# A change to a kernel

A Trainium2 kernel in raw Bass. Each change is traced through the code before it is run; then its result is given, and at the end why.

## The inputs

The reference program's inputs, by name, type and shape:

~~~text
x: float32 [8, 128, 512]
itok_B_3_7: int32 [8]
itok_Bx16_0_63: int32 [8, 16]
itok_B_207_1644: int32 [8]
L0_cond_weight: float32 [8, 512, 512]
L0_attn_wq: float32 [512, 512]
L0_attn_wk: float32 [512, 128]
L0_attn_wv: float32 [512, 128]
L0_attn_wo: float32 [512, 512]
L0_cond2_Wq: float32 [4096, 512]
L0_cond2_Wk: float32 [1024, 512]
L0_cond2_Wv: float32 [1024, 512]
L0_cond2_Wo: float32 [512, 4096]
L0_cond2_q_norm_w: float32 [128]
L0_cond2_k_norm_w: float32 [128]
L0_cond2_k_cache: float32 [64, 32, 8, 128]
L0_cond2_v_cache: float32 [64, 32, 8, 128]
L0_ffn_gate: float32 [8, 16]
L0_ffn_kernel: float32 [512, 512]
L0_ffn_bias: float32 [512]
L0_ffn_lora_A: float32 [16, 32, 512]
L0_ffn_lora_B: float32 [16, 512, 32]
L0_ffn_lora_A_shared: float32 [32, 512]
L0_ffn_lora_B_shared: float32 [512, 32]
~~~

## The kernel

This version passes the check below. Parts that the changes do not touch are left out, as marked.

~~~python
from contextlib import ExitStack
import numpy as np
import concourse.bass as bass
from concourse import mybir
F32 = mybir.dt.float32
R32 = mybir.dt.float32r
BF16 = mybir.dt.bfloat16
I32 = mybir.dt.int32
ALU = mybir.AluOpType
ACT = mybir.ActivationFunctionType
AX = mybir.AxisListType
P = 128
B = 8
D = 512
C = D // P
H1, KV1, HD1 = 32, 8, 16
R1 = H1 // KV1
QKV1 = (H1 + 2 * KV1) * HD1
SCALE1 = HD1 ** -0.5
STEPS = B * KV1
# ... lines 21 to 32 left out
PR1 = KV1 // 2
QCOLS = H1 * HD1
# ... lines 35 to 43 left out
def build_program(nc, I, out):
    ctx = ExitStack()
    with ctx:
# ... lines 47 to 56 left out
        pair = [ctx.enter_context(nc.psum_tensor(f"pair{i}", [P, 2, 512], F32)) for i in range(2)]
        b0, b1, b2, b3 = (pair[0][:, 0, :], pair[0][:, 1, :], pair[1][:, 0, :], pair[1][:, 1, :])
        b4, b5, b6, b7 = (t[:, :] for t in bank)
        xT_h = sb("xT_h", [P, C, B * P], R32)
        xT_l = sb("xT_l", [P, C, B * P], R32)
# ... lines 62 to 69 left out
        lw_raw = s1("lw_raw", [P, C, D])
        lw_h, lw_l = s1("lw_h", [P, C, D], R32), s1("lw_l", [P, C, D], R32)
# ... lines 72 to 74 left out
        wo_raw = sb("wo_raw", [P, R1, D], F32, raw)
# ... lines 76 to 86 left out
        xr = s1("xr", [P, C, P])
        tok_sb = s1("tok_sb", [P, D])
        k_sb = s1("k_sb", [P, KV1 * HD1])
# ... lines 90 to 93 left out
        vp = [s1(f"vp{k}", [P, KV1, 2 * HD1]) for k in range(3)]
        nm1 = [s1(f"nm1_{k}", [P, 4]) for k in range(3)]
        sum1 = [s1(f"sum1_{k}", [P, R1, KV1]) for k in range(2)]
# ... lines 97 to 161 left out
        def ev(name):
            if name not in sem_of:
                sem_of[name] = sem(name)
            return sem_of[name]
        def since(e, name, n):
            if n >= 1:
                e.wait_ge(ev(name), n)
        def f32(ap):
            return ap.bitcast(F32)
        def flat(ap):
            return ap.rearrange("p a b -> p (a b)")
# ... lines 173 to 180 stand in the diff
        def transposed1(e, n):
            e.wait_ge(ev("dv_t1"), n + 1 - steps_evicted_by_act(n + 1))
            since(e, "ac_t1", steps_evicted_by_act(n + 1))
        def phase1_done(e):
            e.wait_ge(ev("dv_x1T"), B)
            e.wait_ge(ev("ac_x1T"), B)
            e.wait_ge(ev("st_x1"), 16 * B)
# ... lines 188 to 196 left out
        def sync_program(e):
            lora_regs = [e.alloc_register(f"lora_id{k}") for k in range(B)]
            page_regs = [e.alloc_register(f"page{k}") for k in range(PAGES_ROW)]
            def load_ids():
                e.dma_start(ids[:, :], I["lora_ids"]).then_inc(ev("ld_ids"), 16)
            def load_x_t(b):
                since(e, "x_split", b)
                e.dma_start(xr[:, :, :], I["x_t"][:, :, token_cols(b)]).then_inc(ev("ld_xr"), 16)
            def load_lora_weight(b):
                if b == 0:
                    e.wait_ge(ev("ld_ids"), 16)
                    e.load(lora_regs, ids[0:1, :])
                if b == 1:
                    e.wait_ge(ev("dv_lw0"), C)
                since(e, "lw_split", b - 1)
                w = e.snap(lora_regs[b], min_val=0, max_val=7)
                if b == 0:
                    for c in range(C):
                        e.dma_start(lw_raw[:, c, :], I["lora_w"][bass.ds(w, 1), :, c, :].rearrange("a p n -> (a p) n"))\
                            .then_inc(ev(f"ld_lw0_{c}"), 16)
                else:
                    e.dma_start(lw_raw[:, :, :], I["lora_w"][bass.ds(w, 1), :, :, :].rearrange("a p c n -> (a p) c n"))\
                        .then_inc(ev("ld_lw"), 16)
            def load_weights1():
                for c in range(C):
                    e.dma_start(w_raw[:, c, :], I["w_qkv1"][:, c, :]).then_inc(ev(f"ld_wa_{c}"), 16)
            def load_lora_factor(m):
                since(e, "pe_leff", m - 1)
                src, half = I[("lora_a", "lora_b")[m // 2]], m % 2
                e.dma_start(la[m % 2], src[:, LH * half:LH * (half + 1)]).then_inc(ev(f"ld_la{m % 2}"), 16)
            def load_gate():
                e.wait_ge(ev("dv_gate0"), 1)
                for j in range(GJ):
                    e.dma_start(gate_bd[N_LORA * j:N_LORA * (j + 1), B * j:B * (j + 1)],
                                I["gate_t"]).then_inc(ev("ld_gate"), 16)
            def store_lora_factor(m):
                dst, half = (aeff_dram, beff_dram)[m // 2], m % 2
                e.wait_ge(ev("dv_leff"), m + 1)
                for k in range(2):
                    e.dma_start(dst.rearrange("j b n -> (j b) n")[:, LH * half + 512 * k:LH * half + 512 * (k + 1)],
                                leff[64 * k:64 * (k + 1), :]).then_inc(ev("st_leff"), 16)
            def store_table(n):
                e.wait_ge(ev("po_tabn"), 2 * (n + 1))
                e.dma_start(tabs_dram[:, :, HD2 * n:HD2 * (n + 1)].rearrange("b p d -> p b d"),
                            tab).then_inc(ev("st_tab"), 16)
            def store_x1(b):
                e.wait_ge(ev("dv_x1"), b + 1)
                e.dma_start(x1_dram[b, :, :], x1[:, :]).then_inc(ev("st_x1"), 16)
            def load_x(b):
                since(e, "dv_x1", b - 1)
                e.dma_start(x_in[b % 2][:, :], I["x"][b, :, :]).then_inc(ev(f"ld_x{b % 2}"), 16)
            def store_kT(b):
                since(e, f"ld_qk{b % 2}", 192 * (b // 2))
                e.wait_ge(ev("dv_kT"), b + 1)
                for part, src in enumerate((qkT_h, qkT_l)):
                    e.dma_start(qk_dram[b % 2, part, :, QCOLS:], f32(src[:, QCOLS:])).then_inc(ev("st_kT"), 16)
            def load_kT(b):
                e.wait_ge(ev("st_kT"), 32 * (b + 1))
                e.wait_ge(ev("dv_zero"), 4)
                since(e, "pe_s1", 8 * (b - 1))
                for half in range(2):
                    for n, part in enumerate((0, 1, 0)):
                        row = 64 * half + HD1 * n
                        src = qk_dram[b % 2, part, :, QCOLS:].rearrange("(r a d) t -> a d r t", a=2, d=HD1)
                        e.dma_start(f32(kbd[b % 2][row:row + HD1, :, half, :]), src[half, :, :, :])\
                            .then_inc(ev(f"ld_qk{b % 2}"), 16)
            def store_qT(b, part):
                e.wait_ge(ev(("ac_qT", "dv_qT")[part]), b + 1)
                e.dma_start(qk_dram[b % 2, part, :, 0:QCOLS], f32((qkT_h, qkT_l)[part][:, 0:QCOLS]))\
                    .then_inc(ev(f"st_qT{part}"), 16)
            def load_qT(b, part):
                e.wait_ge(ev(f"st_qT{part}"), 16 * (b + 1))
                for half in range(2):
                    for n in ((0, 1), (2,))[part]:
                        row = 64 * half + HD1 * n
                        src = qk_dram[b % 2, part, :, 0:QCOLS].rearrange("(a r d) n -> a d r n", a=2, d=HD1)
                        e.dma_start(f32(qst[b % 2][row:row + HD1, :, :]), src[half, :, :, :])\
                            .then_inc(ev(f"ld_qk{b % 2}"), 16)
            def load_cache(i):
# ... lines 276 to 290 left out
                for k in range(PAGES_ROW):
                    page = e.snap(page_regs[k], min_val=0, max_val=PAGES - 1)
                    j, c = k % (P // PAGE), k // (P // PAGE)
                    e.dma_start(kv[i % 2][PAGE * j:PAGE * (j + 1), c, :],
                                I["kv_cache"][g, bass.ds(page, 1), :, :].rearrange("a p n -> (a p) n"))\
                        .then_inc(ev(f"ld_kv{i % 2}"), 16)
            def load_weight(g, c, kind):
# ... lines 298 to 301 left out
                e.dma_start((wst, wost)[kind][:, :], (I["w_qkv2"], I["w_o2"])[kind][g, :, c, :])\
                    .then_inc(ev(f"ld_wg{kind}"), 16)
            def load_ffn():
# ... lines 305 to 314 left out
                e.dma_start(a_sh[:, :, :], I["a_shared"]).then_inc(ev("ld_f"), 16)
            def load_ffn_kernel(c):
                since(e, "po_kern", c)
                e.dma_start(kst[:, :], I["ffn_kernel"][:, c, :]).then_inc(ev("ld_kern"), 16)
            def load_ffn_b():
# ... lines 320 to 325 left out
                for b in range(B):
                    e.dma_start(b_eff[RANK:2 * RANK, b, :], I["b_shared"]).then_inc(ev("ld_b"), 16)
                    e.dma_start(b_eff[2 * RANK:2 * RANK + 1, b, :], I["bias"]).then_inc(ev("ld_b"), 16)
            def load_x1(b):
                if b == 0:
                    e.wait_ge(ev("dv_k_rope"), 2 * GROUPS)
                since(e, "dv_y", b - 1)
                e.dma_start(x1_in[b % 2][:, :], x1_dram[b, :, :]).then_inc(ev(f"ld_x1_{b % 2}"), 16)
            def store_y(b):
                e.wait_ge(ev("dv_y"), b + 1)
                e.dma_start(out[b, :, :], y[b % 2][:, :]).then_inc(ev(f"st_y{b % 2}"), 16)
            load_ids()
# ... lines 338 to 355 stand in the diff
            e.dma_start(inv_freq[:, :], I["inv_freq"].partition_broadcast(P)).then_inc(ev("ld_small"), 16)
            e.dma_start(qw[:, :], I["q_norm_w"].partition_broadcast(P)).then_inc(ev("ld_small"), 16)
# ... lines 358 to 388 stand in the diff
                if n == STEPS - 5:
                    load_cache(0)
            phase1_done(e)
            load_cache(1)
            for i in range(GROUPS):
                if i + 2 < GROUPS:
                    load_cache(i + 2)
# ... lines 396 to 415 left out
        def pool_program(e):
# ... lines 417 to 435 left out
            def split_wo1():
                e.wait_ge(ev("ld_wo"), 16)
                e.tensor_copy(wo_h[:, :, :], wo_raw[:, :, :]).then_inc(ev("po_wo1"), 1)
                e.wait_ge(ev("po_wo1"), 1)
                e.tensor_tensor(wo_l[:, :, :], wo_raw[:, :, :], f32(wo_h[:, :, :]), ALU.subtract)\
                    .then_inc(ev("po_wo1"), 1)
            def split_lora_weight(b):
                cols = token_cols(b)
                e.wait_ge(ev("dv_lw"), b)
                since(e, "pe_cond", b)
                e.tensor_tensor(lw_l[:, :, :], lw_raw[:, :, :], f32(lw_h[:, :, :]), ALU.subtract)\
                    .then_inc(ev("lw_split"), 1)
                e.wait_ge(ev("dv_xh"), b + 1)
                e.tensor_tensor(xT_l[:, :, cols], xr[:, :, :], f32(xT_h[:, :, cols]), ALU.subtract)\
                    .then_inc(ev("x_split"), 1)
            def inverse_rows(b):
                e.wait_ge(ev("dv_inv1"), b + 1)
                since(e, "dv_on", b)
                e.tensor_copy(inv_rows[:, :, :], inv1[:, :, :].broadcast_to([P, H1, HD1])).then_inc(ev("po_inv"), 1)
            def oT_low(b):
                e.wait_ge(ev("ac_oT"), b + 1)
                since(e, "pe_wo1", b)
                e.tensor_tensor(oT_l[:, :], on[:, :], f32(oT_h[:, :]), ALU.subtract).then_inc(ev("po_oT"), 1)
            def masks():
                e.wait_ge(ev("ld_small"), 64)
                e.wait_ge(ev("po_iota"), 2)
                link(e.tensor_copy(lens[:, :], lens_i[:, :]), "tab")
                link(e.tensor_scalar(out=pos[:, :], in0=lens[:, :], scalar1=tok_no[:, 0:1], scalar2=None,
                                     op0=ALU.add), "tab")
                for b in range(B):
                    e.tensor_scalar(out=key_mask[:, b, 0:CACHED], in0=key_no, scalar1=lens[:, b:b + 1],
                                    scalar2=MASKED, op0=ALU.is_ge, op1=ALU.mult).then_inc(ev("po_mask"), 1)
            def angles():
                link(e.tensor_tensor(ang, pos[:, :].unsqueeze(2).broadcast_to([P, B, HALF]),
                                     inv_freq[:, :].unsqueeze(1).broadcast_to([P, B, HALF]), ALU.mult), "tab")
                link(e.tensor_scalar(out=turns, in0=ang, scalar1=float(1 / (2 * np.pi)),
                                     scalar2=MAGIC_ROUND, op0=ALU.mult, op1=ALU.add), "tab")
                link(e.tensor_scalar(out=turns, in0=turns, scalar1=-MAGIC_ROUND, scalar2=None, op0=ALU.add), "tab")
                for part in TWO_PI_PARTS:
                    link(e.tensor_scalar(out=cos, in0=turns, scalar1=-part, scalar2=None, op0=ALU.mult), "tab")
                    link(e.tensor_tensor(ang, ang, cos, ALU.add), "tab")
                e.tensor_scalar(out=ang, in0=ang, scalar1=PI_SAFE, scalar2=-PI_SAFE,
                                op0=ALU.min, op1=ALU.max).then_inc(ev("po_ang"), 1)
            def table(n):
# ... lines 480 to 487 left out
                for half in range(2):
                    f = cos if t == 0 else (ang, sin)[half]
                    part = half if t == 0 else 1 - half
                    e.tensor_tensor(tab[:, :, HALF * half:HALF * (half + 1)], f,
                                    w[:, HALF * part:HALF * (part + 1)].unsqueeze(1).broadcast_to([P, B, HALF]),
                                    ALU.mult).then_inc(ev("po_tabn"), 1)
            def split_weight(g, c, kind):
# ... lines 495 to 497 left out
                e.tensor_tensor(lo[:, c, :], raw[:, :], f32(hi[:, c, :]), ALU.subtract).then_inc(ev(f"po_wg{kind}"), 1)
# ... lines 499 to 527 left out
            def split_v(i):
                e.wait_ge(ev("dv_vh"), i + 1)
                e.tensor_tensor(V_l[:, :, :], kv[i % 2][:, :, HD2:], f32(V_h[:, :, :]), ALU.subtract)\
# ... lines 531 to 535 left out
            def split_ffn_kernel(c):
                e.wait_ge(ev("dv_kern"), c + 1)
                e.tensor_tensor(kern_l[:, c, :], kst[:, :], f32(kern_h[:, c, :]), ALU.subtract)\
                    .then_inc(ev("po_kern"), 1)
            def split_ffn_a(n):
                r = slice(2 * n, 2 * n + 2)
                e.wait_ge(ev("dv_ah"), n + 1)
# ... lines 543 to 567 stand in the diff
                if n == STEPS + 4:
                    newton(0, (0,))
                    rope(0)
                    newton(0, (1, 2))
            phase1_done(e)
            split_v(0)
            for i in range(GROUPS):
# ... lines 575 to 591 left out
        def vector_program(e):
# ... lines 593 to 604 left out
            def x_high(b):
                e.wait_ge(ev("ld_xr"), 16 * (b + 1))
                e.tensor_copy(xT_h[:, :, token_cols(b)], xr[:, :, :]).then_inc(ev("dv_xh"), 1)
            def first_split():
                cols = token_cols(0)
                x_high(0)
                e.wait_ge(ev("dv_xh"), 1)
                e.tensor_tensor(xT_l[:, :, cols], xr[:, :, :], f32(xT_h[:, :, cols]), ALU.subtract)\
                    .then_inc(ev("x_split"), 1)
                for c in range(C):
                    e.wait_ge(ev("ac_lw0"), c + 1)
                    e.tensor_tensor(lw_l[:, c, :], lw_raw[:, c, :], f32(lw_h[:, c, :]), ALU.subtract)\
                        .then_inc(ev("dv_lw0"), 1)
            def weights1_low():
                for c in range(C):
                    e.wait_ge(ev("ac_wa"), c + 1)
                    e.tensor_tensor(wa_l[:, c, :], w_raw[:, c, :], f32(wa_h[:, c, :]), ALU.subtract)\
                        .then_inc(ev("dv_wa"), 1)
            def lora_weight_high(b):
                e.wait_ge(ev("ld_lw"), 16 * b)
# ... lines 625 to 630 stand in the diff
                e.tensor_copy(leff, b2).then_inc(ev("dv_leff"), 1)
            def hT_low(b):
                since(e, "pe_q1", b)
                e.wait_ge(ev("ac_hT"), b + 1)
                e.tensor_tensor(flat(hT_l[:, :, :]), b1, f32(flat(hT_h[:, :, :])), ALU.subtract).then_inc(ev("dv_hT"), 1)
            def kT_low(b):
                since(e, "st_kT", 32 * b)
                e.wait_ge(ev("ac_kT"), b + 1)
                e.tensor_tensor(qkT_l[:, QCOLS:], b1[:, 0:P], f32(qkT_h[:, QCOLS:]), ALU.subtract).then_inc(ev("dv_kT"), 1)
            def qT_low(b):
                since(e, "st_qT1", 16 * b)
                e.wait_ge(ev("ac_qT"), b + 1)
                e.tensor_tensor(qkT_l[:, 0:QCOLS], b1, f32(qkT_h[:, 0:QCOLS]), ALU.subtract).then_inc(ev("dv_qT"), 1)
# ... lines 644 to 662 left out
            def o1_norm(b):
                e.wait_ge(ev("pe_pv1"), 2 * (b + 1))
                e.wait_ge(ev("ac_invT"), b + 1)
                since(e, "po_oT", b)
                if b == 0:
                    e.wait_ge(ev("po_wo1"), 2)
                e.tensor_tensor(on[:, :], b3, invT[:, :], ALU.mult).then_inc(ev("dv_on"), 1)
            def residual1(b):
# ... lines 671 to 674 left out
                e.tensor_tensor(x1[:, :], b2, x_in[b % 2][:, :], ALU.add).then_inc(ev("dv_x1"), 1)
            def x1T_low(b):
                e.wait_ge(ev("ac_x1T"), b + 1)
                cols = token_cols(b)
                e.tensor_tensor(xT_l[:, :, cols], b2.rearrange("p (c t) -> p c t", c=C), f32(xT_h[:, :, cols]),
                                ALU.subtract).then_inc(ev("dv_x1T"), 1)
# ... lines 681 to 685 left out
            def new_v_low(i):
                e.wait_ge(ev("ac_vn"), i + 1)
                e.tensor_tensor(VN_l[i % 2][:, :], b5[:, HD2:2 * HD2], f32(VN_h[i % 2][:, :]), ALU.subtract)\
# ... lines 689 to 702 left out
            def rope(i, part):
# ... lines 704 to 706 left out
                tq = t[:, part, :].rearrange("p (o a d) -> p o a d", o=1, a=2).broadcast_to([P, R2, 2, HALF])
                tk = t[:, 2 + part, :].rearrange("p (a d) -> p a d", a=2)
                if part == 0:
# ... lines 710 to 724 left out
            def cached_kT_low(i):
                e.wait_ge(ev("ac_kt"), i + 1)
                e.tensor_tensor(KT_l[:, 0:CACHED], b0, f32(KT_h[:, 0:CACHED]), ALU.subtract).then_inc(ev("dv_kt"), 1)
            def q2T_low(i):
                e.wait_ge(ev("ac_qt"), i + 1)
                e.tensor_tensor(QT_l[:, :], b1, f32(QT_h[:, :]), ALU.subtract).then_inc(ev("dv_qt"), 1)
            def new_kT_low(i):
                e.wait_ge(ev("ac_ktn"), i + 1)
                e.tensor_tensor(KT_l[:, CACHED:], b4[:, 0:P], f32(KT_h[:, CACHED:]), ALU.subtract)\
# ... lines 734 to 754 left out
            def pT2_low(i, c):
                n = KC * i + c
                e.wait_ge(ev("ac_pt"), n + 1)
                e.tensor_tensor(PT_l[n % 3][:, :], (b6, b7, b2)[n % 3], f32(PT_h[n % 3][:, :]), ALU.subtract)\
                    .then_inc(ev("dv_pt"), 1)
            def o2_low(i):
                e.wait_ge(ev("ac_o"), i + 1)
                e.tensor_tensor(OT_l[:, :], b5, f32(OT_h[:, :]), ALU.subtract).then_inc(ev("dv_o"), 1)
# ... lines 763 to 781 left out
            def ffn_T_low(b):
                k = b % 2
                e.wait_ge(ev("ac_fT"), b + 1)
                e.tensor_tensor(flat(oT3_l[k][:, :, :]), (b0, b1)[k], f32(flat(oT3_h[k][:, :, :])), ALU.subtract)\
                    .then_inc(ev("dv_fT"), 1)
            def ffn_out(b):
                k = b % 2
                e.wait_ge(ev("pe_out"), b + 1)
                e.wait_ge(ev(f"ld_x1_{k}"), 16 * (b // 2 + 1))
                since(e, f"st_y{k}", 16 * (b // 2))
                e.tensor_tensor(y[k][:, :], (b2, b3)[k], x1_in[k][:, :], ALU.add).then_inc(ev("dv_y"), 1)
            zeros()
# ... lines 794 to 823 stand in the diff
                    pT1_out(n - STEP_LAG)
                if s == 0 and 0 <= b - 1 < B:
                    inverse1(b - 1)
                if n in FACTORS_AT:
                    lora_factor(1 + FACTORS_AT.index(n))
                k = n - (8 * (B - 2) + 2) - 2
                if 0 <= k < 2 * C:
                    split_weight(0, k // 2, k % 2)
                if n == STEPS + 4:
# ... lines 833 to 836 left out
                if n == STEPS + 7:
# ... lines 838 to 894 left out
        def scalar_program(e):
            def first_split():
                for c in range(C):
                    e.wait_ge(ev(f"ld_lw0_{c}"), 16)
                    e.activation(lw_h[:, c, :], lw_raw[:, c, :], ACT.Copy).then_inc(ev("ac_lw0"), 1)
# ... lines 900 to 903 left out
            def h1(b):
                e.wait_ge(ev("pe_cond"), b + 1)
                since(e, "pe_qT", b)
                e.activation(tok_sb[:, :], b0, ACT.Copy).then_inc(ev("ac_h"), 1)
            def hT_high(b):
                since(e, "pe_q1", b)
# ... lines 910 to 916 stand in the diff
                since(e, "pe_pv1", 2 * (b - 2))
                e.wait_ge(ev("dv_vzero"), 3)
                dst = vp[b % 3][:, :, :].rearrange("p (q a) (w d) -> p q a w d", a=2, w=2)
                for half in range(2):
                    e.activation(dst[:, :, half, half, :],
                                 v.rearrange("p (q a d) -> p q a d", a=2, d=HD1)[:, :, half, :], ACT.Copy)\
                        .then_inc(ev("ac_kv1"), 1)
            def q1_out(b):
                e.wait_ge(ev("pe_q1"), b + 1)
                since(e, "pe_hT", b + 1)
                e.activation(tok_sb[:, :], b0, ACT.Copy).then_inc(ev("ac_q1"), 1)
            def kT_high(b):
                since(e, "st_kT", 32 * b)
                e.wait_ge(ev("pe_kT"), b + 1)
                e.activation(qkT_h[:, QCOLS:], b1[:, 0:P], ACT.Copy).then_inc(ev("ac_kT"), 1)
            def qT_high(b):
                since(e, "st_qT0", 16 * b)
                e.wait_ge(ev("pe_qT"), b + 1)
                e.activation(qkT_h[:, 0:QCOLS], b1, ACT.Copy).then_inc(ev("ac_qT"), 1)
# ... lines 936 to 949 left out
            def invT_out(b):
                e.wait_ge(ev("pe_invT"), b + 1)
                since(e, "dv_on", b)
                e.activation(invT[:, :], b2, ACT.Copy).then_inc(ev("ac_invT"), 1)
# ... lines 954 to 957 left out
            def x1T_high(b):
                e.wait_ge(ev("pe_x1T"), b + 1)
                e.wait_ge(ev("pe_cond"), b + 1)
                e.activation(xT_h[:, :, token_cols(b)], b2.rearrange("p (c t) -> p c t", c=C), ACT.Copy)\
                    .then_inc(ev("ac_x1T"), 1)
# ... lines 963 to 977 left out
            def cached_kT_high(i):
                e.wait_ge(ev("pe_tk"), i + 1)
                since(e, "pe_s2", 4 * i)
                e.activation(KT_h[:, 0:CACHED], b0, ACT.Copy).then_inc(ev("ac_kt"), 1)
            def q2T_high(i):
                since(e, "pe_s2", 4 * i)
                e.wait_ge(ev("pe_tq"), i + 1)
                e.activation(QT_h[:, :], b1, ACT.Copy).then_inc(ev("ac_qt"), 1)
# ... lines 986 to 1004 left out
            def ffn_T_high(b):
# ... lines 1006 to 1011 left out
                e.activation(flat(oT3_h[k][:, :, :]), (b0, b1)[k], ACT.Copy).then_inc(ev("ac_fT"), 1)
# ... lines 1013 to 1024 left out
            weights1_high()
            h1(0)
            hT_high(0)
            kv1_out(0)
            q1_out(0)
            kT_high(0)
            qT_high(0)
# ... lines 1032 to 1063 stand in the diff
                if n == STEPS + 7:
                    cached_kT_high(0)
                    q2T_high(0)
                    new_kT_high(0)
            phase1_done(e)
            for i in range(GROUPS):
                nxt, prev = i + 1 < GROUPS, i > 0
# ... lines 1071 to 1100 left out
        def tensor_program(e):
            def split_mm(o, pairs, part=0, parts=1):
                size = len(pairs) // parts
                for n in range(size * part, size * (part + 1)):
                    ah, al, bh, bl = pairs[n]
                    e.matmul(o, ah, bh, start=(n == 0), stop=False)
                    e.matmul(o, ah, bl, start=False, stop=False)
                    last = e.matmul(o, al, bh, start=False, stop=(n == len(pairs) - 1))
                return last
# ... lines 1110 to 1113 left out
            def lora_factor(m):
                if m == 0:
                    e.wait_ge(ev("ld_gate"), 16 * GJ)
                e.wait_ge(ev(f"ld_la{m % 2}"), 16 * (m // 2 + 1))
                since(e, "dv_leff", m)
                for k in range(2):
                    last = e.matmul(b2[64 * k:64 * (k + 1), :], gate_bd[:, :], la[m % 2][:, 512 * k:512 * (k + 1)],
                                    start=True, stop=True)
                last.then_inc(ev("pe_leff"), 1)
            def cond(b, part):
                cols = token_cols(b)
                e.wait_ge(ev("x_split"), b + 1)
                if b > 0:
                    e.wait_ge(ev("lw_split"), b)
                since(e, "ac_q1", b)
                for c in range(2 * part, 2 * part + 2):
                    if b == 0:
                        e.wait_ge(ev("dv_lw0"), c + 1)
                    e.matmul(b0, xT_h[:, c, cols], lw_h[:, c, :], start=(c == 0), stop=False)
                    e.matmul(b0, xT_h[:, c, cols], lw_l[:, c, :], start=False, stop=False)
                    last = e.matmul(b0, xT_l[:, c, cols], lw_h[:, c, :], start=False, stop=(c == C - 1))
                if part == 1:
                    last.then_inc(ev("pe_cond"), 1)
            def h1T(b):
                e.wait_ge(ev("ac_h"), b + 1)
                e.wait_ge(ev("po_ident"), 1)
                since(e, "dv_qT", b)
# ... lines 1141 to 1154 stand in the diff
                    last = e.matmul(b0, hT_l[:, c, :], wa_h[:, c, 0:QCOLS], start=False, stop=(c == C - 1))
                if end == C:
# ... lines 1157 to 1163 stand in the diff
                e.wait_ge(ev("dv_kT"), b + 1)
                transpose4(b1, tok_sb[:, :]).then_inc(ev("pe_qT"), 1)
            def scores1(n):
                b, s = divmod(n, 8)
                pr, pair_of_r = s % PR1, s // PR1
                if s == 0:
                    e.wait_ge(ev(f"ld_qk{b % 2}"), 192 * (b // 2 + 1))
# ... lines 1171 to 1183 left out
            def pv1(group):
                b, pair_of_r = divmod(group, 2)
                transposed1(e, 4 * group + 3)
                e.wait_ge(ev("ac_kv1"), 3 * (b + 1))
                since(e, "dv_on", b)
                for half in range(2):
                    for pr in range(PR1):
                        o = b3[32 * pr:32 * (pr + 1), 256 * pair_of_r:256 * (pair_of_r + 1)]
                        last = e.matmul(o.rearrange("p (r t) -> p r t", r=2), vp[b % 3][:, 2 * pr + half, :],
                                        pT[(4 * group + pr) % 6][:, :, half, :], start=(half == 0), stop=(half == 1))
# ... lines 1194 to 1206 stand in the diff
                    e.matmul(b2, oT_h[:, t], wo_l[:, r, :], start=False, stop=False)
                    last = e.matmul(b2, oT_l[:, t], wo_h[:, r, :], start=False, stop=(r == R1 - 1))
                if end == R1:
# ... lines 1210 to 1215 stand in the diff
                w = g % 2
                cols = token_cols(b)
                if i == 0:
                    e.wait_ge(ev("dv_s1"), 4 * STEPS)
                if part == 0:
                    e.wait_ge(ev("po_wg0"), C * (g + 1))
# ... lines 1222 to 1224 left out
                if part < 2:
                    for c in range(2 * part, 2 * part + 2):
                        e.matmul(b4, xT_h[:, c, cols], wg_h[w][:, c, 0:QC], start=(c == 0), stop=False)
                        e.matmul(b4, xT_h[:, c, cols], wg_l[w][:, c, 0:QC], start=False, stop=False)
                        last = e.matmul(b4, xT_l[:, c, cols], wg_h[w][:, c, 0:QC], start=False, stop=(c == C - 1))
                    if part == 1:
                        last.then_inc(ev("pe_q"), 1)
                else:
                    since(e, "dv_o", i - 1)
                    split_mm(b5[:, 0:2 * HD2],
                             [(xT_h[:, c, cols], xT_l[:, c, cols], wg_h[w][:, c, QC:], wg_l[w][:, c, QC:])
                              for c in range(C)]).then_inc(ev("pe_kv"), 1)
            def cached_kT(i):
# ... lines 1238 to 1241 left out
                for c in range(CACHED // P):
                    last = e.transpose(b0[:, P * c:P * (c + 1)], kv[i % 2][:, c, 0:HD2], ident[:, :])
                last.then_inc(ev("pe_tk"), 1)
            def q2T(i):
# ... lines 1246 to 1249 left out
                for h in range(R2):
                    last = e.transpose(b1[:, P * h:P * (h + 1)], qk[:, h, :, :].rearrange("p a d -> p (a d)"),
# ... lines 1252 to 1300 left out
            def wo2(i):
# ... lines 1302 to 1306 left out
                split_mm(b3, [(OT_h[:, P * h:P * (h + 1)], OT_l[:, P * h:P * (h + 1)],
                               wog_h[g % 2][:, h, :], wog_l[g % 2][:, h, :]) for h in range(R2)])\
                    .then_inc(ev("pe_wo2"), 1)
            def ffn_T(b):
                k = b % 2
                t = (b0, b1)[k]
# ... lines 1313 to 1319 left out
            def ffn_ax(b):
# ... lines 1321 to 1328 left out
                split_mm((b4, b5)[k][:, 0:2 * RANK],
# ... lines 1330 to 1349 left out
                e.transpose((b6, b7)[k][0:2 * RANK, 0:P], ax[:, :], ident[:, :]).then_inc(ev("pe_axT"), 1)
            def ffn_out(b):
                k = b % 2
                if b == 0:
                    e.wait_ge(ev("ld_b"), 16 * (GJ + 2 * B))
                    e.wait_ge(ev("po_ones"), 2)
                e.wait_ge(ev("ac_axT"), b + 1)
# ... lines 1357 to 1373 stand in the diff
                if 0 <= n - STEP_LAG < STEPS:
# ... lines 1375 to 1403 stand in the diff
                    proj(0, 0)
                    proj(0, 1)
                if n == STEPS + 3:
                    proj(0, 2)
                    cached_kT(0)
                if n == STEPS + 7:
# ... lines 1410 to 1412 left out
            for i in range(GROUPS):
# ... lines 1414 to 1420 left out
                if nxt:
                    for part in range(3):
                        proj(i + 1, part)
# ... lines 1424 to 1462 left out
def kernel(**inputs):
# ... lines 1464 to 1471 left out
    wo1 = a["L0_attn_wo"].reshape(KV1, R1, HD1, D).transpose(1, 0, 2, 3).reshape(H1 * HD1, D)
# ... lines 1473 to 1479 left out
    arrays = {
# ... lines 1481 to 1487 left out
        "w_o1": chunks(wo1),
# ... lines 1489 to 1504 left out
    I = {k: nc.dram_tensor(f"in_{k}", v.shape, mybir.dt.from_np(v.dtype), kind="ExternalInput").ap()
         for k, v in arrays.items()}
    out = nc.dram_tensor("out_y", (B, P, D), mybir.dt.float32, kind="ExternalOutput").ap()
    build_program(nc, I, out)
    r = run_bass_kernel_spmd(nc, [{f"in_{k}": v for k, v in arrays.items()}], core_ids=[0])
    return r.results[0]["out_y"]
~~~

## The check

Each version is built for the chip and then run in the instruction-level simulator with its race detector on. The run must end, and the outputs must be finite and agree with the reference within bounds. A version can fail by a data race, a semaphore race, a deadlock, NaN or inf, wrong values, a read of memory that it has not written, or a refusal by the build. The simulator fills memory that was never written with NaN and refuses most reads of bytes that still belong to an earlier tile.

## Change 1, to the kernel above

~~~diff
--- before.py
+++ after.py
@@ -173,8 +173,8 @@
         def token_cols(b):
             return slice(P * b, P * (b + 1))
         STEP_LAG = 2
-        TICKS = STEPS + 11
-        FACTORS_AT = (1, 3, 5)
+        TICKS = STEPS + 13
+        FACTORS_AT = (3, 5, 7)
         EVICTED_BY_ACT = (1, 5, 6)
         def steps_evicted_by_act(n):
             return sum(m % 8 in EVICTED_BY_ACT for m in range(n))
@@ -338,18 +338,19 @@
             load_x_t(0)
             load_lora_weight(0)
             load_weights1()
+            load_x_t(1)
+            load_lora_weight(1)
             load_lora_factor(0)
             load_gate()
-            load_x_t(1)
-            load_lora_weight(1)
-            e.dma_start(wo_raw[:, :, :], I["w_o1"]).then_inc(ev("ld_wo"), 16)
             load_lora_factor(1)
             store_kT(0)
+            e.dma_start(wo_raw[:, :, :], I["w_o1"]).then_inc(ev("ld_wo"), 16)
             load_kT(0)
             for part in range(2):
                 store_qT(0, part)
+            load_x_t(2)
+            for part in range(2):
                 load_qT(0, part)
-            load_x_t(2)
             load_lora_weight(2)
             e.dma_start(page_ids[:, :], I["page_ids"]).then_inc(ev("ld_pages"), 16)
             e.dma_start(lens_i[:, :], I["lens"].partition_broadcast(P)).then_inc(ev("ld_small"), 16)
@@ -358,31 +359,36 @@
             e.dma_start(kw[:, :], I["k_norm_w"].partition_broadcast(P)).then_inc(ev("ld_small"), 16)
             load_x(0)
             load_x(1)
-            store_lora_factor(0)
             load_lora_factor(2)
             for n in range(TICKS):
                 b, s = divmod(n, 8)
-                if s == 1 and 0 <= b - 2 < B:
-                    store_x1(b - 2)
-                if s == 1 and b + 3 < B:
-                    load_x_t(b + 3)
-                    load_lora_weight(b + 3)
+                if s == 0 and b + 1 < B:
+                    store_kT(b + 1)
+                if n == 0:
+                    load_x_t(3)
+                    load_lora_weight(3)
+                    store_lora_factor(0)
+                if s == 1 and b + 1 < B:
+                    load_kT(b + 1)
                 if s == 2 and b + 1 < B:
-                    store_kT(b + 1)
-                    load_kT(b + 1)
-                if s == 3 and b + 1 < B:
                     for part in range(2):
                         store_qT(b + 1, part)
+                    for part in range(2):
                         load_qT(b + 1, part)
+                if s == 3 and 0 <= b - 2 < B:
+                    store_x1(b - 2)
                 if s == 3 and 2 <= b < B:
                     load_x(b)
+                if s == 5 and b + 4 < B:
+                    load_x_t(b + 4)
+                    load_lora_weight(b + 4)
                 if n in FACTORS_AT:
                     m = 1 + FACTORS_AT.index(n)
                     store_lora_factor(m)
                     if m == 1:
                         load_lora_factor(3)
-                if s == 4 and 3 <= b < 7:
-                    store_table(b - 3)
+                if s == 7 and 2 <= b < 6:
+                    store_table(b - 2)
                 k = n - (8 * (B - 2) + 2)
                 if 0 <= k < 2 * C:
                     load_weight(0, k // 2, k % 2)
@@ -543,25 +549,23 @@
                 e.tensor_tensor(a_l[:, r, :, :], a_eff[:, r, :, :], f32(a_h[:, r, :, :]), ALU.subtract)\
                     .then_inc(ev("po_al"), 1)
             constants()
-            split_lora_weight(1)
             split_wo1()
             split_lora_weight(2)
             for n in range(TICKS):
                 b, s = divmod(n, 8)
-                if s == 4:
-                    if 0 <= b - 1 < B:
-                        oT_low(b - 1)
-                    if b + 3 < B:
-                        split_lora_weight(b + 3)
+                if s == 1 and b + 3 < B:
+                    split_lora_weight(b + 3)
+                if s == 3 and 0 <= b - 1 < B:
+                    oT_low(b - 1)
                 if s == 0:
                     if 0 <= b - 1 < B:
                         inverse_rows(b - 1)
-                    if b == 1:
-                        masks()
-                    if b == 2:
-                        angles()
-                    if 3 <= b < 7:
-                        table(b - 3)
+                if n == 5:
+                    masks()
+                if n == 13:
+                    angles()
+                if s == 4 and 2 <= b < 6:
+                    table(b - 2)
                 k = n - (8 * (B - 2) + 2) - 2
                 if 0 <= k < 2 * C:
                     split_weight(0, k // 2, k % 2)
@@ -625,6 +629,14 @@
                 since(e, "pe_cond", b)
                 e.tensor_copy(lw_h[:, :, :], lw_raw[:, :, :]).then_inc(ev("dv_lw"), 1)
                 x_high(b)
+            def second_split():
+                cols = token_cols(1)
+                lora_weight_high(1)
+                e.wait_ge(ev("dv_xh"), 2)
+                e.tensor_tensor(xT_l[:, :, cols], xr[:, :, :], f32(xT_h[:, :, cols]), ALU.subtract)\
+                    .then_inc(ev("x_split"), 1)
+                e.tensor_tensor(lw_l[:, :, :], lw_raw[:, :, :], f32(lw_h[:, :, :]), ALU.subtract)\
+                    .then_inc(ev("lw_split"), 1)
             def lora_factor(m):
                 since(e, "st_leff", 32 * m)
                 e.wait_ge(ev("pe_leff"), m + 1)
@@ -794,30 +806,31 @@
             first_split()
             weights1_low()
             hT_low(0)
+            kT_low(0)
+            second_split()
+            qT_low(0)
             lora_factor(0)
-            kT_low(0)
-            lora_weight_high(1)
-            qT_low(0)
             hT_low(1)
+            kT_low(1)
             lora_weight_high(2)
             max1(0)
             for n in range(TICKS):
                 b, s = divmod(n, 8)
                 if s == 0 and 0 <= b - 2 < B:
                     residual1(b - 2)
-                if s == 1 and b + 1 < B:
-                    kT_low(b + 1)
-                if s == 2:
+                if s == 1:
                     if b + 1 < B:
                         qT_low(b + 1)
-                    if 0 <= b - 2 < B:
-                        x1T_low(b - 2)
-                if s == 3 and 0 <= b - 1 < B:
+                    if b + 3 < B:
+                        lora_weight_high(b + 3)
+                if s == 2 and 0 <= b - 1 < B:
                     o1_norm(b - 1)
-                if s == 4 and b + 3 < B:
-                    lora_weight_high(b + 3)
-                if s == 5 and b + 2 < B:
+                if s == 4 and 0 <= b - 2 < B:
+                    x1T_low(b - 2)
+                if s == 3 and b + 2 < B:
                     hT_low(b + 2)
+                if s == 7 and b + 2 < B:
+                    kT_low(b + 2)
                 if n + 1 < STEPS:
                     max1(n + 1)
                 if 0 <= n - STEP_LAG < STEPS and (n - STEP_LAG) % 8 not in EVICTED_BY_ACT:
@@ -910,7 +923,7 @@
                 e.wait_ge(ev("pe_hT"), b + 1)
                 e.activation(flat(hT_h[:, :, :]), b1, ACT.Copy).then_inc(ev("ac_hT"), 1)
             def kv1_out(b):
-                k, v = b0[:, 0:KV1 * HD1], b0[:, KV1 * HD1:2 * KV1 * HD1]
+                k, v = b1[:, 0:KV1 * HD1], b1[:, KV1 * HD1:2 * KV1 * HD1]
                 e.wait_ge(ev("pe_kv1"), b + 1)
                 since(e, "pe_kT", b)
                 e.activation(k_sb[:, :], k, ACT.Copy).then_inc(ev("ac_kv1"), 1)
@@ -1032,32 +1045,35 @@
             h1(1)
             hT_high(1)
             kv1_out(1)
+            q1_out(1)
+            kT_high(1)
             for n in range(TICKS):
                 b, s = divmod(n, 8)
-                if s == 1 and b + 1 < B:
-                    q1_out(b + 1)
-                    kT_high(b + 1)
-                if s == 2:
+                if s == 1:
+                    if b + 2 < B:
+                        h1(b + 2)
                     if b + 1 < B:
                         qT_high(b + 1)
-                    if 0 <= b - 2 < B:
-                        x1T_high(b - 2)
-                if s == 3 and 0 <= b - 1 < B:
+                if s == 2 and 0 <= b - 1 < B:
                     invT_out(b - 1)
-                if s == 4:
-                    if b + 2 < B:
-                        h1(b + 2)
+                if s == 4 and 0 <= b - 2 < B:
+                    x1T_high(b - 2)
+                if s == 3:
                     if 0 <= b - 1 < B:
                         oT_high(b - 1)
+                    if b + 2 < B:
+                        hT_high(b + 2)
                 if s == 5 and b + 2 < B:
-                    hT_high(b + 2)
+                    kv1_out(b + 2)
                 if s == 6 and b + 2 < B:
-                    kv1_out(b + 2)
+                    q1_out(b + 2)
+                if s == 7 and b + 2 < B:
+                    kT_high(b + 2)
                 if n < STEPS:
                     exp1(n)
                 if 0 <= n - STEP_LAG < STEPS and (n - STEP_LAG) % 8 in EVICTED_BY_ACT:
                     pT1_out(n - STEP_LAG)
-                if n == 22:
+                if n == 18:
                     sines()
                 if n == STEPS + 4:
                     squares(0)
@@ -1141,14 +1157,14 @@
                 transpose4(b1, tok_sb[:, :]).then_inc(ev("pe_hT"), 1)
             def kv1(b):
                 e.wait_ge(ev("dv_hT"), b + 1)
-                e.wait_ge(ev("ac_h"), b + 1)
                 if b == 0:
                     e.wait_ge(ev("dv_wa"), C)
-                split_mm(b0[:, 0:2 * KV1 * HD1],
+                split_mm(b1[:, 0:2 * KV1 * HD1],
                          [(hT_h[:, c, :], hT_l[:, c, :], wa_h[:, c, QCOLS:], wa_l[:, c, QCOLS:])
                           for c in range(C)]).then_inc(ev("pe_kv1"), 1)
             def q1(b, first, end):
-                e.wait_ge(ev("ac_kv1"), 3 * (b + 1))
+                e.wait_ge(ev("dv_hT"), b + 1)
+                e.wait_ge(ev("ac_h"), b + 1)
                 for c in range(first, end):
                     e.matmul(b0, hT_h[:, c, :], wa_h[:, c, 0:QCOLS], start=(c == 0), stop=False)
                     e.matmul(b0, hT_h[:, c, :], wa_l[:, c, 0:QCOLS], start=False, stop=False)
@@ -1157,7 +1173,6 @@
                     last.then_inc(ev("pe_q1"), 1)
             def k1T(b):
                 e.wait_ge(ev("ac_kv1"), 3 * (b + 1))
-                e.wait_ge(ev("dv_hT"), b + 1)
                 e.transpose(b1[:, 0:P], k_sb[:, :], ident[:, :]).then_inc(ev("pe_kT"), 1)
             def q1T(b):
                 e.wait_ge(ev("ac_q1"), b + 1)
@@ -1194,13 +1209,14 @@
                 last.then_inc(ev("pe_pv1"), 1)
             def inv1T(b):
                 e.wait_ge(ev("po_inv"), b + 1)
-                since(e, "dv_x1T", b)
+                since(e, "dv_x1T", b - 1)
+                since(e, "dv_x1", b)
                 if b == 0:
                     e.wait_ge(ev("dv_leff"), 4)
                 transpose4(b2, inv_rows[:, :, :].rearrange("p h d -> p (h d)")).then_inc(ev("pe_invT"), 1)
             def wo1(b, first, end):
                 e.wait_ge(ev("po_oT"), b + 1)
-                e.wait_ge(ev("ac_invT"), b + 1)
+                since(e, "dv_x1T", b)
                 for r in range(first, end):
                     t = slice(P * r, P * (r + 1))
                     e.matmul(b2, oT_h[:, t], wo_h[:, r, :], start=(r == 0), stop=False)
@@ -1210,6 +1226,7 @@
                     last.then_inc(ev("pe_wo1"), 1)
             def x1T(b):
                 e.wait_ge(ev("dv_x1"), b + 1)
+                since(e, "ac_invT", min(b + 2, B))
                 transpose4(b2, x1[:, :]).then_inc(ev("pe_x1T"), 1)
             def proj(i, part):
                 g, b = divmod(i, B)
@@ -1357,17 +1374,19 @@
                 e.matmul((b2, b3)[k], axT[k][:, :], b_eff[:, b, :], start=False, stop=True).then_inc(ev("pe_out"), 1)
             cond(0, 0)
             cond(0, 1)
-            lora_factor(0)
             h1T(0)
             kv1(0)
             q1(0, 0, C)
             k1T(0)
             q1T(0)
+            lora_factor(0)
             cond(1, 0)
             cond(1, 1)
             h1T(1)
             kv1(1)
-            q1(1, 0, 1)
+            q1(1, 0, C)
+            k1T(1)
+            cond(2, 0)
             scores1(0)
             for n in range(TICKS):
                 b, s = divmod(n, 8)
@@ -1375,29 +1394,34 @@
                     p1T(n - STEP_LAG)
                 if n + 1 < STEPS:
                     scores1(n + 1)
-                if s == 0 and b + 1 < B:
-                    q1(b + 1, 1, C)
-                    k1T(b + 1)
-                if s == 1:
+                if s == 0:
                     if b + 1 < B:
                         q1T(b + 1)
-                    if 0 <= b - 2 < B:
-                        x1T(b - 2)
-                if s in (1, 3) and b + 2 < B:
-                    cond(b + 2, s // 2)
-                if s == 2 and 0 <= b - 1 < B:
-                    pv1(2 * (b - 1) + 1)
+                    if b + 2 < B:
+                        cond(b + 2, 1)
+                if s == 1 and 0 <= b - 1 < B:
                     inv1T(b - 1)
+                if s == 3 and 0 <= b - 2 < B:
+                    x1T(b - 2)
+                if s == 2:
+                    if 0 <= b - 1 < B:
+                        pv1(2 * (b - 1) + 1)
+                    if b + 2 < B:
+                        h1T(b + 2)
                 if s == 4 and b + 2 < B:
-                    h1T(b + 2)
+                    kv1(b + 2)
+                    q1(b + 2, 0, 1)
                 if s in (5, 6, 7) and 0 <= b - 1 < B:
                     wo1(b - 1, s - 5, (1, 2, 4)[s - 5])
                 if s == 5 and b + 2 < B:
-                    kv1(b + 2)
-                if s == 6 and b < B:
-                    pv1(2 * b)
-                if s == 7 and b + 2 < B:
-                    q1(b + 2, 0, 1)
+                    q1(b + 2, 1, C)
+                if s == 6:
+                    if b + 2 < B:
+                        k1T(b + 2)
+                    if b < B:
+                        pv1(2 * b)
+                if s == 7 and b + 3 < B:
+                    cond(b + 3, 0)
                 if n in FACTORS_AT:
                     lora_factor(1 + FACTORS_AT.index(n))
                 if n == STEPS:
~~~

### Trace

1. The diff, in order.
 - Constants: TICKS 75 to 77, FACTORS_AT (1,3,5) to (3,5,7).
 - SP: x_t(1)/lora weight(1) load earlier, `wo_raw` after `store_kT(0)`; stores and loads change ticks.
 - Pool: `split_lora_weight(1)` leaves; masks, angles, table and oT_low move.
 - Vector: `second_split` arrives (xT_l, lw_l, `x_split`, `lw_split`); kT_low runs a tick group ahead.
 - ACT: `kv1_out` reads b1; q1_out(1)/kT_high(1) enter the prologue; sines at n=18.
 - PE: kv1 writes b1; waits of kv1, q1, k1T, inv1T, wo1 and x1T change; cond(2,0) enters the prologue; the loop is reordered.

2. Does `second_split` read or overwrite early? `lora_weight_high(1)` waits `ld_lw` 16 and `pe_cond` 1, so cond(0) has finished with lw_h and lw_l. It copies lw_h (`dv_lw`), then xT_h (`dv_xh`). The next line waits `dv_xh` 2. That increment belongs to the later of two copies on VectorE, whose queue the Trainium skill (PSUM page) calls strict FIFO. The lw_h copy is thus older than an already completed one when lw_l is computed. This is the one intermediate fact worth keeping in mind: there is no direct `dv_lw` wait.

3. Can two producers of `x_split` or `lw_split` satisfy a wait wrongly? Vector makes lw_split 1; Pool makes 2 after `dv_lw` 2. `lora_weight_high(2)` needs `ld_lw` 32, whose DMA waits lw_split 1. Ordered. x_split 1 and 2 are Vector's; Pool's 3 needs `dv_xh` 3, behind `ld_xr` 48, whose load waits x_split 2. Pool's lw_l write also waits pe_cond 2, which itself waited lw_split 1.

4. Prologue deadlock? PE: cond(0), h1T(0), kv1(0), q1(0), k1T(0), q1T(0), lora_factor(0), cond(1). q1T(0) needs dv_kT 1; Vector now runs kT_low(0) before second_split. h1T(1) needs dv_qT 1, behind second_split, which needs only pe_cond 1 and the early SP loads. Vector lora_factor(0) needs pe_leff 1, issued after q1T(0), whose needs are met. kT_low(1) needs st_kT 32, from SP store_kT(0). cond(2,0) needs x_split 3, lw_split 2 and ac_q1 2: Pool split(2) follows wo_raw's load, which waits only for dv_kT 1; ACT q1_out(1) is in its prologue. No cycle.

5. `wo_raw` shares a named region. Its load moved later on SP, behind dv_kT 1, so it gains ordering. `o1_norm(0)` retains `po_wo1` 2.

6. Bank b1 sequence: h1T(b), kv1(b), k1T(b), q1T(b), h1T(b+1). kv1 waits `dv_hT` b+1, which follows ac_hT. k1T waits `ac_kv1` 3(b+1), covering the k copy and both v copies. q1T waits dv_kT b+1; h1T(b+1) waits dv_qT b+1. Every removed wait has its replacement on this chain.

7. Bank b0 sequence: cond, q1, cond. q1 now waits `ac_h`, releasing cond's result. cond waits `ac_q1` b. In the loop cond(b+3,0) is at s=7 and its other half at the next s=0; the prologue cond(2,0) pairs with n=0's cond(2,1). q1(b+2) is split over s=4 and s=5. No other b0 write falls inside either accumulation. kv1 precedes q1, so `pe_q1` still protects hT_h and hT_l.

8. Bank b2: iteration 1 has inv1T(0) at n=9, after dv_leff 4. wo1(0) lost `ac_invT` 1; could it overwrite b2 under ACT's read? `po_oT` 1 follows ac_oT and dv_on, and o1_norm waits ac_invT. Order survives.
 Middle trip b=3: residual1(1) at n=24 gives dv_x1 2; inv1T(2) at n=25 waits exactly dv_x1 2. x1T(1) at n=27 waits ac_invT min(3,8)=3, that is invT_out(2). x1T_low(1) makes dv_x1T 2, and wo1(2) at n=29 waits that.
 Last: inv1T(7) n=65, wo1(7) n=69 to 71, residual1(7) n=72, x1T(7) n=75 with ac_invT 8, x1T_low(7) n=76. TICKS=77 includes 76.

9. Loop deadlock, by tick. At s=0 q1T(b+1) uses q1_out from s=6 and kT_low from s=7 of the previous trip. At s=1 h1 needs cond finished at s=0. At s=2 h1T needs ac_h and dv_qT from s=1. hT at s=3, kv1 and q1 start at s=4, kv1_out at s=5, k1T and q1_out at s=6, kT copies at s=7. Each points back, or to work of the same tick that does not depend on the waiter.

10. SP data reuse. load_x_t(4) at n=5 waits x_split 4, from Pool n=1; lora_weight_high(4) is at n=9. Indices 0 to 2, 3, then 4 to 7 cover all eight batches. store_kT(1) at n=0 has dv_kT 2. load_kT(b+1) still waits pe_s1 8b before load_qT rewrites qst. store_kT retains the ld_qk count of 192 per same-parity batch, protecting qk_dram.

11. vp[(b+2)%3] last served pv1 of batch b-1; kv1_out waits pe_pv1 2b, reached at PE s=2, before s=5. k1T ahead of pv1(2b) in s=6 waits kv1_out(b+2), which does not need pv1(2b).

12. Factors: stores at n=0,3,5,7 supply st_leff 32, 64, 96 for the next Vector copy; la[0] reload waits pe_leff 1 and la[1] reload pe_leff 2. Earlier factor copies are behind dv_leff on PE.

13. Tables: masks n=5 needs four ld_small DMAs, all in SP's prologue. angles n=13, sines n=18, tables n=20,28,36,44, stores n=23 to 47 keep their order. Aliases and waits of sines and table are in lines left out; masks now precedes inverse_rows(0), and no printed line shows a buffer it shares.

14. Forecast: no printed fault is met. The riskiest new access is lw_l reading the fresh lw_h in second_split, closed by `e.wait_ge(ev("dv_xh"), 2)` on the in-order engine; next is x1T over inverse data in b2, closed by the new `ac_invT` wait. The remaining doubt lies in unseen aliases and in the tail.

Verdict before the run: it passes the check (chance of passing: 86 in 100).

### Result

The version passed the check. It also gave the right result on a Trainium2 chip.

## Why change 1 passed

A near version deadlocked:

~~~text
DeadlockException: Deadlock detected!
simulate(): machine quiescent with 13 timeline(s) still parked — deadlock:
  Core 0: PE waits for DVE, DVE waits for PE.
  Core 0: PE is stuck at I-22537 (Matmult, kernel.py:1130): dv_x1T (Sem148) is 0 and must be >= 1. DVE I-13088 (TensorTensor, kernel.py:691) would add 1, but comes 2 instructions after I-13085, where DVE is stuck; 7 more instructions would add to it.
  Core 0: DVE is stuck at I-13085 (EventSemaphore, just before kernel.py:681): pe_pv1 (Sem210) is 3 and must be >= 4. PE I-22561 (Matmult, kernel.py:1209) would add 1, but comes 20 instructions after I-22537, where PE is stuck; 12 more instructions would add to it.
[cut]
~~~

From that version to this one (the hunks that bear on the fault; one other is left out):

~~~diff
--- before.py
+++ after.py
@@ -174,5 +174,5 @@
             return slice(P * b, P * (b + 1))
         STEP_LAG = 2
-        TICKS = STEPS + 11
+        TICKS = STEPS + 13
         FACTORS_AT = (3, 5, 7)
         EVICTED_BY_ACT = (1, 5, 6)
@@ -824,9 +824,8 @@
                     if b + 3 < B:
                         lora_weight_high(b + 3)
-                if s == 2:
-                    if 0 <= b - 1 < B:
-                        o1_norm(b - 1)
-                    if 0 <= b - 2 < B:
-                        x1T_low(b - 2)
+                if s == 2 and 0 <= b - 1 < B:
+                    o1_norm(b - 1)
+                if s == 4 and 0 <= b - 2 < B:
+                    x1T_low(b - 2)
                 if s == 3 and b + 2 < B:
                     hT_low(b + 2)
@@ -1056,9 +1055,8 @@
                     if b + 1 < B:
                         qT_high(b + 1)
-                if s == 2:
-                    if 0 <= b - 1 < B:
-                        invT_out(b - 1)
-                    if 0 <= b - 2 < B:
-                        x1T_high(b - 2)
+                if s == 2 and 0 <= b - 1 < B:
+                    invT_out(b - 1)
+                if s == 4 and 0 <= b - 2 < B:
+                    x1T_high(b - 2)
                 if s == 3:
                     if 0 <= b - 1 < B:
@@ -1212,5 +1210,6 @@
             def inv1T(b):
                 e.wait_ge(ev("po_inv"), b + 1)
-                since(e, "dv_x1T", b)
+                since(e, "dv_x1T", b - 1)
+                since(e, "dv_x1", b)
                 if b == 0:
                     e.wait_ge(ev("dv_leff"), 4)
@@ -1218,5 +1217,5 @@
             def wo1(b, first, end):
                 e.wait_ge(ev("po_oT"), b + 1)
-                e.wait_ge(ev("ac_invT"), b + 1)
+                since(e, "dv_x1T", b)
                 for r in range(first, end):
                     t = slice(P * r, P * (r + 1))
@@ -1228,4 +1227,5 @@
             def x1T(b):
                 e.wait_ge(ev("dv_x1"), b + 1)
+                since(e, "ac_invT", min(b + 2, B))
                 transpose4(b2, x1[:, :]).then_inc(ev("pe_x1T"), 1)
             def proj(i, part):
@@ -1400,9 +1400,8 @@
                     if b + 2 < B:
                         cond(b + 2, 1)
-                if s == 1:
-                    if 0 <= b - 2 < B:
-                        x1T(b - 2)
-                    if 0 <= b - 1 < B:
-                        inv1T(b - 1)
+                if s == 1 and 0 <= b - 1 < B:
+                    inv1T(b - 1)
+                if s == 3 and 0 <= b - 2 < B:
+                    x1T(b - 2)
                 if s == 2:
                     if 0 <= b - 1 < B:
~~~

The easiest place to break is the wait of PE's `inv1T`. Its transposes overwrite `b2`, so the `wo1` sum there, and the transposed x1 before it, must have been read out first. The result must not be made to depend on work queued behind `inv1T` itself. The lines that hold this are `since(e, "dv_x1T", b - 1)` and `since(e, "dv_x1", b)`. Of these two, `inv1T(1)` at n=17 needs only dv_x1 1, which `residual1(0)` makes at n=16; its other wait, po_inv 2, comes from Pool's `inverse_rows(1)` at n=16.

The near version had `since(e, "dv_x1T", b)`, so `inv1T(1)` needed dv_x1T 1. Its Vector queue placed `o1_norm(1)` before `x1T_low(0)` at s=2, and `o1_norm(1)` waits pe_pv1 4. The fourth increment comes from `pv1(3)`, which PE issues at n=18, after `inv1T(1)`. The message shows this pair: dv_x1T is 0 and must be 1, pe_pv1 is 3 and must be 4.

Weakening the wait alone would let the inverse overwrite the transposed x1 in `b2`. The order is therefore swapped as well: `x1T(b-2)` now follows `inv1T(b-1)`. It waits `since(e, "ac_invT", min(b + 2, B))`, and `wo1` waits `since(e, "dv_x1T", b)`. The copies `x1T_high` and `x1T_low` move to s=4, and TICKS grows so that n=76 exists for batch 7. The deciding rule, in-order queues with waits that must point back, comes from the code and the message.

The trace in hindsight. The forecast was right. Step 8 decided it: its recounted values hold (n=24, 25, 27, 29; last n=76 under TICKS=77), and they show the `b2` handovers of a middle trip. It proves the handovers but never puts the question of the cycle between `inv1T`, `pv1` and `x1T_low`; step 9 walks only the projection chain.

Step 4 is false in "which waits only for dv_kT 1": SP also passes x_split 1, dv_lw0 4 and dv_gate0 1 before the `wo_raw` load. No cycle follows from these.

Step 8 rests on left-out lines of `oT_high` for po_oT following dv_on, and step 13 on left-out aliases. The pass, in the simulator and on the chip, found no fault at either doubt. Step 14 ranks `lw_l` first; the near run points to `inv1T`.

To carry over. When the order of work on a shared PSUM bank is changed across in-order queues, check for each wait that its producer does not stand behind an instruction needing later work of the waiting engine. Then check that each weakened wait is matched by one guarding the bank's new order.
